# A change to a kernel

A Trainium2 kernel in Tile for eight cores. Each change is traced through the code before it is run; then its result is given, and at the end why.

## The inputs

From the reference program:

~~~python
kernel_name = 'mk_cond_seq_d1_seqx_r4_b30a02'
~~~

The reference program's inputs, by name, type and shape, before any split over the cores:

~~~text
x: bfloat16 [2, 1024, 256]
cond_1024: bfloat16 [2, 256]
L0_cond_norm1_w: bfloat16 [256]
L0_cond_film1_w: bfloat16 [256, 512]
L0_cond_film1_b: bfloat16 [512]
L0_cond_q_w: bfloat16 [256, 256]
L0_cond_q_b: bfloat16 [256]
L0_cond_k_w: bfloat16 [256, 256]
L0_cond_k_b: bfloat16 [256]
L0_cond_v_w: bfloat16 [256, 256]
L0_cond_v_b: bfloat16 [256]
L0_cond_proj_w: bfloat16 [256, 256]
L0_cond_proj_b: bfloat16 [256]
L0_cond_norm2_w: bfloat16 [256]
L0_cond_film2_w: bfloat16 [256, 512]
L0_cond_film2_b: bfloat16 [512]
L0_cond_mlp_w1: bfloat16 [256, 1024]
L0_cond_mlp_b1: bfloat16 [1024]
L0_cond_mlp_w2: bfloat16 [1024, 256]
L0_cond_mlp_b2: bfloat16 [256]
~~~

## The kernel

This version passes the check below.

~~~python
from concourse import bass, mybir
from concourse.libnrt import (
    PhysicalAddress,
    get_dma_mask_from_physical,
    logical_to_physical_core_id,
)
from concourse.masks import make_identity
F32 = mybir.dt.float32
BF16 = mybir.dt.bfloat16
ACT = mybir.ActivationFunctionType
ALU = mybir.AluOpType
AX = mybir.AxisListType
ENG = mybir.EngineType
PRE = "L0_cond_"
def input_shard_spec():
    return {"x": ("core_a", None, None), "cond_1024": ("core_a", None)}
def kernel(tc, ins, outs):
    nc = tc.nc
    out = outs[0]
    x = ins["x"]
    w = {k[len(PRE):]: v for k, v in ins.items() if k.startswith(PRE)}
    cond = ins["cond_1024"]
    with (
        tc.sbuf_pool(name="const", bufs=1) as cp,
        tc.sbuf_pool(name="junk", bufs=6) as jp,
        tc.psum_pool(name="pss", bufs=3) as pss,
        tc.psum_pool(name="psu", bufs=2) as psu,
        tc.psum_pool(name="psm", bufs=3) as psm,
        tc.manual_schedule(),
    ):
        every = cp.tile([128, 2, 7, 256], BF16, name="every")
        groups = [list(range(8))]
        condr = cp.tile([2, 128], BF16, name="condr")
        vecA = cp.tile([6, 128], BF16, name="vecA")
        qbr = cp.tile([2, 128], BF16, name="qbr")
        vecB = cp.tile([16, 128], BF16, name="vecB")
        rowb = cp.tile([128, 2, 256], BF16, name="rowb")
        xr = cp.tile([128, 8, 256], BF16, name="xr")
        own = xr
        wt = {}
        for name, cols in (("q_w", 256), ("k_w", 256), ("v_w", 256), ("proj_w", 256),
                           ("film1_w", 512), ("film2_w", 512), ("mlp_w1", 1024)):
            wt[name] = cp.tile([128, 2, cols], BF16, name=name)
        w2 = cp.tile([128, 8, 256], BF16, name="w2")
        def rows(ap, n):
            return ap[:].rearrange("(r c) -> r c", r=n)
        def wload(eng, name):
            eng.dma_start(out=wt[name][:], in_=w[name][:, :].rearrange("(k p) c -> p k c", p=128))
        wload(nc.scalar, "q_w")
        wload(nc.scalar, "k_w")
        nc.scalar.dma_start(out=condr[:], in_=cond[0, :].rearrange("(r c) -> r c", r=2))
        def film1(eng, half):
            eng.dma_start(out=wt["film1_w"][:, :, half * 256:(half + 1) * 256],
                          in_=w["film1_w"][:, half * 256:(half + 1) * 256].rearrange("(k p) c -> p k c", p=128))
        film1(nc.scalar, 0)
        nc.scalar.preload_act_table_set("natural_log_exp_and_others")
        pid = nc.sync.partition_id()
        for c in range(4):
            nc.sync.dma_start(
                out=xr[:, 2 * c:2 * c + 2, :],
                in_=x[0, bass.ds(((pid + c) % 4) * 256, 256), :].rearrange("(p t) d -> p t d", t=2),
            )
            if c == 1:
                film1(nc.sync, 1)
        wload(nc.sync, "v_w")
        wload(nc.sync, "proj_w")
        wload(nc.sync, "film2_w")
        wload(nc.sync, "mlp_w1")
        nc.sync.dma_start(out=w2[:], in_=w["mlp_w2"][:, :].rearrange("(k p) c -> p k c", p=128))
        wz = cp.tile([128, 512], BF16, name="wz")
        nc.vector.memset(wz[:], 0.0)
        ident = cp.tile([128, 128], BF16, name="ident")
        make_identity(nc, ident[:])
        onec = cp.tile([128, 1], BF16, name="onec")
        nc.vector.memset(onec[:], 1.0)
        epsb = cp.tile([128, 1], F32, name="epsb")
        nc.vector.memset(epsb[:], 1e-6)
        nc.gpsimd.dma_start(out=vecA[2:6, :], in_=rows(w["film1_b"], 4))
        nc.gpsimd.dma_start(out=vecA[0:2, :], in_=rows(w["norm1_w"], 2))
        nc.gpsimd.dma_start(out=qbr[:], in_=rows(w["q_b"], 2))
        def filler(pool, tag):
            p = pool.tile([128, 512], F32, name="wp", tag=tag)
            def fill(n, cols=128):
                for _ in range(n):
                    nc.tensor.matmul(p[:, :cols], lhsT=wz[:, :128], rhs=wz[:, :cols], start=True, stop=True)
            return fill
        with tc.collective(replica_groups=groups, shared_outs=[every[:]], sems=8) as cc:
            nc.gpsimd.dma_start(out=vecB[0:2, :], in_=rows(w["v_b"], 2))
            nc.gpsimd.dma_start(out=vecB[2:4, :], in_=rows(w["norm2_w"], 2))
            nc.gpsimd.dma_start(out=vecB[4:8, :], in_=rows(w["film2_b"], 4))
            nc.gpsimd.dma_start(out=vecB[8:16, :], in_=rows(w["mlp_b1"], 8))
            nc.gpsimd.dma_start(out=rowb[:, 0, :], in_=w["proj_b"][:].partition_broadcast(128))
            nc.gpsimd.dma_start(out=rowb[:, 1, :], in_=w["mlp_b2"][:].partition_broadcast(128))
            mhalf = cp.tile([128, 1], F32, name="mhalf")
            nc.gpsimd.memset(mhalf[:], -0.5)
            def transpose(dst_ps, src):
                nc.tensor.transpose(dst_ps, src, ident[: src.shape[0], : src.shape[0]])
            def columns(src, n, name):
                p = psm.tile([128, n], BF16, name="colp", tag="m")
                transpose(p[:], src[:])
                c = cp.tile([128, n], F32, name=name)
                nc.vector.tensor_copy(c[:], p[:])
                return c
            def wT(name, engine, pool=psm, tag="m"):
                p = pool.tile([128, 2, 256], BF16, name="wtp", tag=tag)
                for k in range(2):
                    for j in range(2):
                        transpose(p[:, k, j * 128:(j + 1) * 128], wt[name][:, j, k * 128:(k + 1) * 128])
                t = cp.tile([128, 2, 256], BF16, name=name + "T")
                engine(t[:], p[:])
                return t
            def merge(l, r, p, d):
                for j in range(2):
                    nc.tensor.matmul(p, lhsT=l[:, j, d * 128:(d + 1) * 128], rhs=r[:, j, :],
                                     start=(j == 0), stop=(j == 1))
            def film_mm(fw, condc, fps=None, cols=range(4)):
                if fps is None:
                    fps = psm.tile([128, 4], F32, name="fps", tag="m")
                for c in cols:
                    for k in range(2):
                        nc.tensor.matmul(fps[:, c:c + 1], lhsT=fw[:, k, c * 128:(c + 1) * 128],
                                         rhs=condc[:, k:k + 1], start=(k == 0), stop=(k == 1))
                return fps
            def film(fps, bias, nw, tag):
                ss = cp.tile([128, 4], F32, name="fss" + tag)
                nc.vector.tensor_tensor(out=ss[:], in0=fps[:], in1=bias, op=ALU.add)
                a = cp.tile([128, 2], F32, name="a" + tag)
                nc.vector.scalar_tensor_tensor(out=a[:], in0=ss[:, 0:2], scalar=1.0, in1=nw,
                                               op0=ALU.add, op1=ALU.mult)
                return a, ss[:, 2:4]
            def matvec(lhs, rhs):
                p = psm.tile([128, 2], F32, name="cps", tag="m")
                for m in range(2):
                    for k in range(2):
                        nc.tensor.matmul(p[:, m:m + 1], lhsT=lhs[:, k, m * 128:(m + 1) * 128],
                                         rhs=rhs[:, k:k + 1], start=(k == 0), stop=(k == 1))
                return p
            def sumsq_dve(dst, src, start=0.0):
                j = jp.tile([128, 256], BF16, name="jd", tag="jd")
                nc.vector.tensor_tensor_reduce(out=j[:], in0=src, in1=src, scale=1.0, scalar=start,
                                               op0=ALU.mult, op1=ALU.add, accum_out=dst)
            def sumsq_act(dst, src):
                j = jp.tile([128, 256], BF16, name="ja", tag="ja")
                nc.scalar.activation(out=j[:], in_=src, func=ACT.Square, accum_out=dst)
            def ln_ms(dst, ss):
                nc.scalar.activation(out=dst, in_=ss, func=ACT.Ln, scale=1.0 / 256, bias=epsb[:])
            def rstd_act(dst, lnv, ss):
                ln_ms(lnv, ss)
                nc.scalar.activation(out=dst, in_=lnv, func=ACT.Exp, scale=-0.5)
            xT = cp.tile([128, 2, 8, 128], BF16, name="xT")
            xn = cp.tile([128, 8, 256], BF16, name="xn")
            ssq = cp.tile([128, 8], F32, name="ssq")
            lnv = cp.tile([128, 8], F32, name="lnv")
            rr = cp.tile([128, 8], F32, name="rr")
            def scale_dve(t):
                nc.vector.tensor_scalar(xn[:, t, :], xr[:, t, :], rr[:, t:t + 1], None, op0=ALU.mult)
            def scale_act(t):
                nc.scalar.activation(out=xn[:, t, :], in_=xr[:, t, :], func=ACT.Copy, scale=rr[:, t:t + 1])
            def rstd_keys(c):
                rstd_act(rr[:, 2 * c:2 * c + 2], lnv[:, 2 * c:2 * c + 2], ssq[:, 2 * c:2 * c + 2])
            def xtrans_mm(c):
                p = psm.tile([128, 2, 2, 128], BF16, name="xtp", tag="m")
                for t in range(2):
                    for d in range(2):
                        transpose(p[:, d, t, :], xn[:, 2 * c + t, d * 128:(d + 1) * 128])
                return p
            def xtrans(c, copy):
                p = xtrans_mm(c)
                copy(xT[:, :, 2 * c:2 * c + 2, :], p[:])
            fill = filler(psu, "u")
            fill(5, 512)
            wqT = wT("q_w", nc.vector.tensor_copy)
            sumsq_act(ssq[:, 0:1], xr[:, 0, :])
            sumsq_dve(ssq[:, 1:2], xr[:, 1, :])
            rstd_keys(0)
            cps = psm.tile([128, 2], BF16, name="condp", tag="m")
            transpose(cps[:], condr[:])
            condc = cp.tile([128, 2], BF16, name="condc")
            nc.vector.tensor_copy(condc[:], cps[:])
            wkT = wT("k_w", nc.vector.tensor_copy)
            vcA = columns(vecA, 6, "vcA")
            fill(5)
            gp = [pss.tile([128, 256], F32, name="gps", tag="s") for d in range(2)]
            fps1 = film_mm(wt["film1_w"], condc, cols=(0, 1))
            merge(wqT, wkT, gp[0][:], 0)
            ssa = cp.tile([128, 2], F32, name="ssa")
            nc.vector.tensor_tensor(out=ssa[:], in0=fps1[:, 0:2], in1=vcA[:, 2:4], op=ALU.add)
            a1 = cp.tile([128, 2], F32, name="a1")
            nc.vector.scalar_tensor_tensor(out=a1[:], in0=ssa[:], scalar=1.0, in1=vcA[:, 0:2],
                                           op0=ALU.add, op1=ALU.mult)
            fps1s = psm.tile([128, 4], F32, name="fps", tag="m")
            film_mm(wt["film1_w"], condc, fps1s, (2, 3))
            merge(wqT, wkT, gp[1][:], 1)
            qbc_ps = psm.tile([128, 2], BF16, name="qbp", tag="m")
            transpose(qbc_ps[:], qbr[:])
            sumsq_act(ssq[:, 2:3], xr[:, 2, :])
            for t in range(2):
                scale_dve(t)
            G = cp.tile([128, 2, 256], BF16, name="G")
            nc.scalar.activation(out=G[:, 0, :], in_=gp[0][:], func=ACT.Copy, scale=a1[:, 0:1])
            s1 = cp.tile([128, 2], F32, name="s1")
            nc.vector.tensor_tensor(out=s1[:], in0=fps1s[:, 2:4], in1=vcA[:, 4:6], op=ALU.add)
            s1b = cp.tile([128, 2], BF16, name="s1b")
            nc.vector.tensor_copy(s1b[:], s1[:])
            qbc = cp.tile([128, 2], F32, name="qbc")
            nc.vector.tensor_copy(qbc[:], qbc_ps[:])
            nc.vector.tensor_scalar(G[:, 1, :], gp[1][:], a1[:, 1:2], None, op0=ALU.mult)
            sumsq_act(ssq[:, 3:4], xr[:, 3, :])
            rstd_keys(1)
            p_x0 = xtrans_mm(0)
            cqp = matvec(wt["q_w"], s1b)
            nc.vector.tensor_copy(xT[:, :, 0:2, :], p_x0[:])
            cq = cp.tile([128, 2], BF16, name="cq")
            nc.vector.tensor_tensor(out=cq[:], in0=cqp[:], in1=qbc[:], op=ALU.add)
            a1s = cp.tile([128, 2], F32, name="a1s")
            nc.vector.tensor_scalar(a1s[:], a1[:], 1.0 / 16, None, op0=ALU.mult)
            fill(6)
            PT = cp.tile([128, 2, 256], BF16, name="PT")
            pps = []
            for e in range(2):
                p = pss.tile([128, 256], F32, name="ptp", tag="s")
                for d in range(2):
                    nc.tensor.matmul(p[:], lhsT=G[:, d, e * 128:(e + 1) * 128], rhs=xT[:, d, 0:2, :],
                                     start=(d == 0), stop=(d == 1))
                pps.append(p)
                if e == 0:
                    gk = matvec(wkT, cq)
            for t in (5, 7):
                sumsq_act(ssq[:, t:t + 1], xr[:, t, :])
            nc.gpsimd.tensor_scalar(xn[:, 3, :], xr[:, 3, :], rr[:, 3:4], None, op0=ALU.mult)
            scale_dve(2)
            sumsq_dve(ssq[:, 6:7], xr[:, 6, :])
            sumsq_dve(ssq[:, 4:5], xr[:, 4, :])
            gcol = cp.tile([128, 2], F32, name="gcol")
            nc.vector.tensor_tensor(out=gcol[:], in0=gk[:], in1=a1s[:], op=ALU.mult)
            nc.scalar.activation(out=PT[:, 0, :], in_=pps[0][:], func=ACT.Identity,
                                 scale=a1s[:, 0:1], bias=gcol[:, 0:1])
            nc.vector.tensor_scalar(PT[:, 1, :], pps[1][:], a1s[:, 1:2], gcol[:, 1:2],
                                    op0=ALU.mult, op1=ALU.add)
            p_wvT = psu.tile([128, 2, 256], BF16, name="wtp", tag="u")
            for k in range(2):
                for j in range(2):
                    transpose(p_wvT[:, k, j * 128:(j + 1) * 128], wt["v_w"][:, j, k * 128:(k + 1) * 128])
            cvp = matvec(wt["v_w"], s1b)
            fill(4)
            xtrans(1, nc.vector.tensor_copy)
            rstd_act(rr[:, 4:8], lnv[:, 4:8], ssq[:, 4:8])
            xres = cp.tile([128, 2, 256], F32, name="xres")
            ownb = cp.tile([128, 2, 256], F32, name="ownb")
            AT = cp.tile([128, 2, 8, 128], BF16, name="AT")
            def score_tile():
                return pss.tile([128, 4, 128], F32, name="sp", tag="s")
            def scores(p, t, h, js=range(4)):
                for j in js:
                    for e in range(2):
                        nc.tensor.matmul(p[:, j, :], lhsT=xT[:, e, 4 * h + j, :], rhs=PT[:, e, t * 128:(t + 1) * 128],
                                         start=(j == 0 and e == 0), stop=(e == 1), skip_group_check=True)
            def exps(p, t, h):
                nc.scalar.activation(out=AT[:, t, 4 * h:4 * h + 4, :], in_=p[:], func=ACT.Exp)
            ups = [None, None]
            def values(t, h, js=None):
                if h == 0:
                    ups[t] = psu.tile([128, 256], F32, name="ups", tag="u")
                p = ups[t]
                for j in js or range(4 * h, 4 * h + 4):
                    for e in range(2):
                        nc.tensor.matmul(p[:, e * 128:(e + 1) * 128], lhsT=xn[:, j, e * 128:(e + 1) * 128], rhs=AT[:, t, j, :],
                                         start=(j == 0 and e == 0), stop=(j == 7), skip_group_check=True)
            def row_sums(t):
                for j in range(8):
                    nc.tensor.matmul(lps[:, t:t + 1], lhsT=AT[:, t, j, :], rhs=onec[:],
                                     start=(t == 0 and j == 0), stop=(j == 7), skip_group_check=True)
            s00 = score_tile()
            scores(s00, 0, 0, range(2))
            vcB = columns(vecB, 16, "vcB")
            scores(s00, 0, 0, range(2, 4))
            scale_dve(4)
            scale_act(5)
            scale_dve(6)
            scale_act(7)
            exps(s00, 0, 0)
            s10 = score_tile()
            scores(s10, 1, 0, range(2))
            cv = cp.tile([128, 2], F32, name="cv")
            nc.vector.tensor_tensor(out=cv[:], in0=cvp[:], in1=vcB[:, 0:2], op=ALU.add)
            cvb = cp.tile([128, 2, 128], BF16, name="cvb")
            nc.gpsimd.tensor_copy(cvb[:], cv[:].unsqueeze(2).to_broadcast([128, 2, 128]))
            for t in range(2):
                nc.gpsimd.tensor_tensor(out=ownb[:, t, :], in0=own[:, t, :], in1=rowb[:, 0, :], op=ALU.add)
            wvT = cp.tile([128, 2, 256], BF16, name="v_wT")
            nc.vector.tensor_copy(wvT[:], p_wvT[:])
            xtrans(2, nc.vector.tensor_copy)
            scores(s10, 1, 0, range(2, 3))
            xtrans(3, nc.vector.tensor_copy)
            wvp = cp.tile([128, 2, 256], BF16, name="wvp")
            def merge_values(d):
                p = psm.tile([128, 256], F32, name="wvpp", tag="m")
                merge(wvT, wt["proj_w"], p[:], d)
                nc.vector.tensor_scalar(wvp[:, d, :], p[:], a1[:, d:d + 1], None, op0=ALU.mult)
            merge_values(0)
            s01 = score_tile()
            scores(s01, 0, 1)
            exps(s01, 0, 1)
            values(0, 0)
            scores(s10, 1, 0, range(3, 4))
            exps(s10, 1, 0)
            fps2 = film_mm(wt["film2_w"], condc)
            merge_values(1)
            a2, s2 = film(fps2, vcB[:, 4:8], vcB[:, 2:4], "2")
            a2r = cp.tile([128, 2], F32, name="a2r")
            nc.vector.tensor_scalar(a2r[:], a2[:], 16.0, None, op0=ALU.mult)
            s11 = score_tile()
            values(0, 1)
            lps = psm.tile([128, 4], F32, name="lps", tag="m")
            row_sums(0)
            cyp = psm.tile([128, 256], F32, name="cyp", tag="m")
            for k in range(2):
                nc.tensor.matmul(cyp[:], lhsT=cvb[:, k, :], rhs=wt["proj_w"][:, k, :], start=(k == 0), stop=(k == 1))
            scores(s11, 1, 1, range(2))
            UT = cp.tile([128, 2, 2, 128], BF16, name="UT")
            rL = cp.tile([128, 2], F32, name="rL")
            x1 = cp.tile([128, 2, 256], F32, name="x1")
            h2T = cp.tile([128, 2, 2, 128], BF16, name="h2T")
            ss2 = cp.tile([128, 2], F32, name="ss2")
            r2 = cp.tile([128, 2], F32, name="r2")
            x1b = cp.tile([128, 2, 256], BF16, name="x1b")
            diag = cp.tile([128, 2, 128], BF16, name="diag")
            g = cp.tile([128, 8, 2, 128], BF16, name="g")
            res = cp.tile([128, 2, 256], BF16, name="res")
            x1p = cp.tile([128, 2, 256], F32, name="x1p")
            def collect(t):
                nc.vector.tensor_copy(UT[:, t], ups[t][:].rearrange("p (a b) -> p a b", a=2))
            def project(t, p):
                for e in range(2):
                    nc.tensor.matmul(p[:, 0:256], lhsT=UT[:, t, e, :], rhs=wvp[:, e, :], start=(e == 0), stop=(e == 1))
            def add_constant(t):
                nc.vector.tensor_tensor(out=xres[:, t, :], in0=cyp[:], in1=ownb[:, t, :], op=ALU.add)
            def add_residual(t, p):
                nc.vector.scalar_tensor_tensor(out=x1[:, t, :], in0=p[:, 0:256], scalar=rL[:, t:t + 1], in1=xres[:, t, :],
                                               op0=ALU.mult, op1=ALU.add)
            def residual(t, p):
                add_residual(t, p)
                sumsq_dve(ss2[:, t:t + 1], x1[:, t, :], 256e-6)
                nc.gpsimd.tensor_tensor(out=r2[:, t:t + 1], in0=ss2[:, t:t + 1], in1=mhalf[:], op=ALU.pow)
            def residual_out(t):
                nc.gpsimd.tensor_tensor(out=x1p[:, t, :], in0=x1[:, t, :], in1=rowb[:, 1, :], op=ALU.add)
            def norm2_copy(t):
                nc.vector.tensor_copy(x1b[:, t, :], x1[:, t, :])
            def norm2_diag(t):
                nc.vector.tensor_scalar(diag[:, t, :], ident[:], r2[:, t:t + 1], None, op0=ALU.mult)
            def norm2(t):
                ps = []
                for d in range(2):
                    p = psm.tile([128, 128], F32, name="x2p", tag="m")
                    nc.tensor.matmul(p[:], lhsT=x1b[:, t, d * 128:(d + 1) * 128], rhs=diag[:, t, :], start=True, stop=True)
                    ps.append(p)
                nc.vector.tensor_scalar(h2T[:, 0, t, :], ps[0][:], a2r[:, 0:1], s2[:, 0:1], op0=ALU.mult, op1=ALU.add)
                nc.scalar.activation(out=h2T[:, 1, t, :], in_=ps[1][:], func=ACT.Identity,
                                     scale=a2r[:, 1:2], bias=s2[:, 1:2])
            def up_bias(i):
                p = pss.tile([128, 4, 128], F32, name="m1p", tag="s")
                nc.scalar.activation(out=p[:], in_=vcB[:, 8 + 4 * i:12 + 4 * i].unsqueeze(2).to_broadcast([128, 4, 128]),
                                     func=ACT.Copy)
                return p
            def up(t, i, p):
                for j in range(4):
                    for d in range(2):
                        c = (i * 4 + j) * 128
                        nc.tensor.matmul(p[:, j, :], lhsT=wt["mlp_w1"][:, d, c:c + 128], rhs=h2T[:, d, t, :],
                                         start=False, stop=(d == 1), skip_group_check=True)
                nc.scalar.activation(out=g[:, 4 * i:4 * i + 4, t, :], in_=p[:], func=ACT.Gelu)
            def down(t, p, js, start, stop):
                for k, j in enumerate(js):
                    nc.tensor.matmul(p[:, 0:256], lhsT=g[:, j, t, :], rhs=w2[:, j, :],
                                     start=start and k == 0, stop=stop and k == len(js) - 1)
            def finish(t, p):
                nc.vector.tensor_tensor(out=res[:, t, :], in0=p[:, 0:256], in1=x1p[:, t, :], op=ALU.add)
            good = cp.tile([128, 2, 2], BF16, name="good")
            count = cp.tile([1, 1], mybir.dt.int32, name="count")
            def redo():
                nc.scalar.preload_act_table_set("natural_log_exp_and_others")
                A = cp.tile([128, 2, 8, 128], BF16, name="A")
                mx = cp.tile([128, 2, 8], F32, name="mx")
                ST = cp.tile([128, 8, 128], F32, name="ST")
                mrow = cp.tile([1, 8, 128], BF16, name="mrow")
                nm = cp.tile([128, 2], F32, name="nm")
                L2 = cp.tile([128, 2, 2], F32, name="L2")
                lnL = cp.tile([128, 2], F32, name="lnL")
                ln2 = cp.tile([128, 1], F32, name="ln2")
                sc = cp.tile([128, 256], F32, name="sc")
                eps256 = cp.tile([128, 1], F32, name="eps256")
                nc.gpsimd.memset(eps256[:], 256e-6)
                room = [psu.tile([128, 512], F32, name="room", tag="u") for h in range(2)]
                def copy(dst, src):
                    nc.scalar.activation(out=dst, in_=src, func=ACT.Copy)
                for t in range(2):
                    for h, p in enumerate(room):
                        p4 = p[:].rearrange("p (a b) -> p a b", a=4)
                        scores(p4, t, h)
                        copy(ST[:, 4 * h:4 * h + 4, :], p4)
                    nc.gpsimd.tensor_reduce(out=mrow[:], in_=ST[:], axis=AX.C, op=ALU.max)
                    for j in range(8):
                        nc.tensor.matmul(room[0][:, j:j + 1], lhsT=mrow[:, j, :], rhs=onec[0:1, :],
                                         start=(j == 0), stop=True, skip_group_check=True)
                    copy(mx[:, t, :], room[0][:, 0:8])
                    for j in range(1, 8):
                        nc.gpsimd.tensor_scalar(mx[:, t, 0:1], mx[:, t, 0:1], mx[:, t, j:j + 1], None, op0=ALU.max)
                    nc.gpsimd.tensor_scalar(nm[:, t:t + 1], mx[:, t, 0:1], -1.0, None, op0=ALU.mult)
                    for h, p in enumerate(room):
                        for e in range(2):
                            nc.tensor.matmul(p[:], lhsT=PT[:, e, t * 128:(t + 1) * 128],
                                             rhs=xT[:, e, 4 * h:4 * h + 4, :], start=(e == 0), stop=(e == 1))
                    for h, p in enumerate(room):
                        nc.scalar.activation(out=A[:, t, 4 * h:4 * h + 4, :], in_=p[:].rearrange("p (a b) -> p a b", a=4),
                                             func=ACT.Exp, bias=nm[:, t:t + 1], accum_out=L2[:, t, h:h + 1])
                    nc.scalar.activation(out=lnL[:, t:t + 1], in_=L2[:, t, 0:1], func=ACT.Ln, bias=L2[:, t, 1:2])
                    nc.scalar.activation(out=rL[:, t:t + 1], in_=lnL[:, t:t + 1], func=ACT.Exp, scale=-1.0)
                    for h, p in enumerate(room):
                        for j in range(4):
                            nc.tensor.matmul(p[:, j * 128:(j + 1) * 128], lhsT=A[:, t, 4 * h + j, :], rhs=ident[:],
                                             start=(j == 0), stop=True, skip_group_check=True)
                        copy(AT[:, t, 4 * h:4 * h + 4, :], p[:].rearrange("p (a b) -> p a b", a=4))
                    for j in range(8):
                        for e in range(2):
                            nc.tensor.matmul(room[0][:, e * 128:(e + 1) * 128], lhsT=xn[:, j, e * 128:(e + 1) * 128],
                                             rhs=AT[:, t, j, :], start=(j == 0 and e == 0), stop=(j == 7), skip_group_check=True)
                    copy(UT[:, t], room[0][:, 0:256].rearrange("p (a b) -> p a b", a=2))
                project(0, room[1])
                nc.scalar.activation(out=sc[:], in_=room[1][:, 0:256], func=ACT.Copy, scale=rL[:, 0:1])
                nc.gpsimd.tensor_tensor(out=x1[:, 0, :], in0=sc[:], in1=xres[:, 0, :], op=ALU.add)
                sumsq_act(ss2[:, 0:1], x1[:, 0, :])
                nc.scalar.activation(out=ln2[:], in_=ss2[:, 0:1], func=ACT.Ln, bias=eps256[:])
                nc.scalar.activation(out=r2[:, 0:1], in_=ln2[:], func=ACT.Exp, scale=-0.5)
                nc.scalar.preload_act_table_set("gelu_and_others")
                copy(x1b[:, 0, :], x1[:, 0, :])
                nc.scalar.activation(out=diag[:, 0, :], in_=ident[:], func=ACT.Copy, scale=r2[:, 0:1])
                for d, p in enumerate(room):
                    nc.tensor.matmul(p[:, 0:128], lhsT=x1b[:, 0, d * 128:(d + 1) * 128], rhs=diag[:, 0, :], start=True, stop=True)
                    nc.scalar.activation(out=h2T[:, d, 0, :], in_=p[:, 0:128], func=ACT.Identity,
                                         scale=a2r[:, d:d + 1], bias=s2[:, d:d + 1])
            def inverse(t):
                nc.vector.reciprocal(rL[:, t:t + 1], lps[:, t:t + 1])
            collect(0)
            inverse(0)
            u00 = up_bias(0)
            u01 = up_bias(1)
            y0 = psm.tile([128, 256], F32, name="yp", tag="m")
            project(0, y0)
            scores(s11, 1, 1, range(2, 4))
            exps(s11, 1, 1)
            nc.scalar.preload_act_table_set("gelu_and_others")
            add_constant(0)
            residual(0, y0)
            norm2_copy(0)
            values(1, 0)
            row_sums(1)
            nc.vector.tensor_scalar(good[:, 0, :], lps[:, 0:2], 1e25, None, op0=ALU.is_le)
            nc.vector.tensor_scalar(good[:, 1, :], lps[:, 0:2], 1e-25, None, op0=ALU.is_ge)
            inverse(1)
            values(1, 1, (4, 5, 6))
            for i in range(4):
                nc.tensor.matmul(lps[0:1, 2:3], lhsT=good[:, i // 2, i % 2:i % 2 + 1], rhs=onec[:],
                                 start=False, stop=(i == 3), skip_group_check=True)
            values(1, 1, (7,))
            fill = filler(psu, "u")
            fill(4)
            nc.vector.tensor_copy(count[:], lps[0:1, 2:3])
            norm2_diag(0)
            collect(1)
            norm2(0)
            fill(6)
            add_constant(1)
            y1 = psm.tile([128, 256], F32, name="yp", tag="m")
            rows_good = nc.values_load(count[:1, :1], engines=[ENG.PE, ENG.Pool, ENG.Activation], min_val=0, max_val=512,
                                       skip_runtime_bounds_check_because="a count of ones")
            with tc.If(rows_good < 512, preferred_fallthrough_block=False):
                redo()
            project(1, y1)
            u11 = up_bias(1)
            up(0, 0, u00)
            up(0, 1, u01)
            residual(1, y1)
            norm2_copy(1)
            norm2_diag(1)
            residual_out(0)
            residual_out(1)
            u10 = up_bias(0)
            d0, d1 = (psu.tile([128, 512], F32, name="m2p", tag="u") for t in range(2))
            down(0, d0, range(4), True, False)
            norm2(1)
            down(0, d0, range(4, 8), False, True)
            finish(0, d0)
            up(1, 1, u11)
            up(1, 0, u10)
            down(1, d1, range(4, 8), True, False)
            down(1, d1, range(4), False, True)
            finish(1, d1)
            oflat = out[:, :, :].rearrange("b n d -> (b n) d").rearrange("(r p t) d -> p t r d", p=128, t=2)
            sets = (((1, 2), (3, 4, 5, 6), (7,)), ((1, 2), (3,), (4,), (5, 6), (7,)))
            first = (0, 3)
            for arm in tc.SwitchCoreId([ENG.Pool, ENG.SP, ENG.Activation], n=128):
                rank = arm.logical % 8
                if rank == 0:
                    cc.wait_entry_barrier(synchronizes=[every[:]])
                    def arrive(t, k):
                        inc = 0
                        for r in sets[t][k]:
                            src = logical_to_physical_core_id(arm.logical + r)
                            inc += get_dma_mask_from_physical(src, arm.pa.phys).bit_count()
                        cc.wait_inc(cc.sems[first[t] + k], inc, acquire=[every[:, t, sets[t][k][0] - 1:sets[t][k][-1]]])
                    def store(eng, t, k):
                        lo, hi = sets[t][k][0], sets[t][k][-1] + 1
                        eng.dma_start(out=oflat[:, t, lo:hi], in_=every[:, t, lo - 1:hi - 1])
                    for t in range(2):
                        for k in range(len(sets[t])):
                            arrive(t, k)
                    nc.sync.dma_start(out=oflat[:, 0, 0], in_=res[:, 0, :])
                    store(nc.sync, 0, 0)
                    store(nc.sync, 0, 1)
                    store(nc.scalar, 0, 2)
                    nc.scalar.dma_start(out=oflat[:, 1, 0], in_=res[:, 1, :])
                    store(nc.sync, 1, 0)
                    store(nc.scalar, 1, 2)
                    store(nc.sync, 1, 3)
                    store(nc.scalar, 1, 1)
                    store(nc.sync, 1, 4)
                else:
                    root = PhysicalAddress.from_phys(logical_to_physical_core_id(arm.logical - rank))
                    mask = get_dma_mask_from_physical(arm.pa.phys, root.phys)
                    for t in range(2):
                        k = [rank in ranks for ranks in sets[t]].index(True)
                        cc.remote_dma(every[:, t, rank - 1], res[:, t, :], remote_sem=cc.sems[first[t] + k], pid=root.pnc,
                                      routing_id=root.rid, dma_engine_mask=mask)
~~~

## The check

Each version is built for the chip and then run in the instruction-level simulator with its race detector on. The run must end, and the outputs must be finite and agree with the reference within bounds. A version can fail by a data race, a semaphore race, a deadlock, NaN or inf, wrong values, a read of memory that it has not written, or a refusal by the build. The simulator fills memory that was never written with NaN and refuses most reads of bytes that still belong to an earlier tile. Tile gives a tile its slot at its first write; tiles of one tag take their slots in the order in which the code first writes them, while other ready work may be reordered; a deadlock over slots is found when the kernel is built.

## Change 1, to the kernel above

~~~diff
--- before.py
+++ after.py
@@ -32,8 +32,8 @@
         groups = [list(range(8))]
         condr = cp.tile([2, 128], BF16, name="condr")
         vecA = cp.tile([6, 128], BF16, name="vecA")
-        qbr = cp.tile([2, 128], BF16, name="qbr")
-        vecB = cp.tile([16, 128], BF16, name="vecB")
+        qbr = cp.tile([4, 128], BF16, name="qbr")
+        vecB = cp.tile([14, 128], BF16, name="vecB")
         rowb = cp.tile([128, 2, 256], BF16, name="rowb")
         xr = cp.tile([128, 8, 256], BF16, name="xr")
         own = xr
@@ -77,7 +77,8 @@
         nc.vector.memset(epsb[:], 1e-6)
         nc.gpsimd.dma_start(out=vecA[2:6, :], in_=rows(w["film1_b"], 4))
         nc.gpsimd.dma_start(out=vecA[0:2, :], in_=rows(w["norm1_w"], 2))
-        nc.gpsimd.dma_start(out=qbr[:], in_=rows(w["q_b"], 2))
+        nc.gpsimd.dma_start(out=qbr[0:2, :], in_=rows(w["q_b"], 2))
+        nc.gpsimd.dma_start(out=qbr[2:4, :], in_=rows(w["v_b"], 2))
         def filler(pool, tag):
             p = pool.tile([128, 512], F32, name="wp", tag=tag)
             def fill(n, cols=128):
@@ -85,10 +86,9 @@
                     nc.tensor.matmul(p[:, :cols], lhsT=wz[:, :128], rhs=wz[:, :cols], start=True, stop=True)
             return fill
         with tc.collective(replica_groups=groups, shared_outs=[every[:]], sems=8) as cc:
-            nc.gpsimd.dma_start(out=vecB[0:2, :], in_=rows(w["v_b"], 2))
-            nc.gpsimd.dma_start(out=vecB[2:4, :], in_=rows(w["norm2_w"], 2))
-            nc.gpsimd.dma_start(out=vecB[4:8, :], in_=rows(w["film2_b"], 4))
-            nc.gpsimd.dma_start(out=vecB[8:16, :], in_=rows(w["mlp_b1"], 8))
+            nc.gpsimd.dma_start(out=vecB[0:2, :], in_=rows(w["norm2_w"], 2))
+            nc.gpsimd.dma_start(out=vecB[2:6, :], in_=rows(w["film2_b"], 4))
+            nc.gpsimd.dma_start(out=vecB[6:14, :], in_=rows(w["mlp_b1"], 8))
             nc.gpsimd.dma_start(out=rowb[:, 0, :], in_=w["proj_b"][:].partition_broadcast(128))
             nc.gpsimd.dma_start(out=rowb[:, 1, :], in_=w["mlp_b2"][:].partition_broadcast(128))
             mhalf = cp.tile([128, 1], F32, name="mhalf")
@@ -123,7 +123,7 @@
                 return fps
             def film(fps, bias, nw, tag):
                 ss = cp.tile([128, 4], F32, name="fss" + tag)
-                nc.vector.tensor_tensor(out=ss[:], in0=fps[:], in1=bias, op=ALU.add)
+                nc.vector.tensor_tensor(out=ss[:], in0=fps, in1=bias, op=ALU.add)
                 a = cp.tile([128, 2], F32, name="a" + tag)
                 nc.vector.scalar_tensor_tensor(out=a[:], in0=ss[:, 0:2], scalar=1.0, in1=nw,
                                                op0=ALU.add, op1=ALU.mult)
@@ -168,7 +168,8 @@
                 p = xtrans_mm(c)
                 copy(xT[:, :, 2 * c:2 * c + 2, :], p[:])
             fill = filler(psu, "u")
-            fill(5, 512)
+            fill(4, 512)
+            fill(3)
             wqT = wT("q_w", nc.vector.tensor_copy)
             sumsq_act(ssq[:, 0:1], xr[:, 0, :])
             sumsq_dve(ssq[:, 1:2], xr[:, 1, :])
@@ -177,8 +178,11 @@
             transpose(cps[:], condr[:])
             condc = cp.tile([128, 2], BF16, name="condc")
             nc.vector.tensor_copy(condc[:], cps[:])
+            p_vcA = psm.tile([128, 6], BF16, name="colp", tag="m")
+            transpose(p_vcA[:], vecA[:])
+            vcA = cp.tile([128, 6], F32, name="vcA")
+            nc.vector.tensor_copy(vcA[:], p_vcA[:])
             wkT = wT("k_w", nc.vector.tensor_copy)
-            vcA = columns(vecA, 6, "vcA")
             fill(5)
             gp = [pss.tile([128, 256], F32, name="gps", tag="s") for d in range(2)]
             fps1 = film_mm(wt["film1_w"], condc, cols=(0, 1))
@@ -191,7 +195,7 @@
             fps1s = psm.tile([128, 4], F32, name="fps", tag="m")
             film_mm(wt["film1_w"], condc, fps1s, (2, 3))
             merge(wqT, wkT, gp[1][:], 1)
-            qbc_ps = psm.tile([128, 2], BF16, name="qbp", tag="m")
+            qbc_ps = psm.tile([128, 4], BF16, name="qbp", tag="m")
             transpose(qbc_ps[:], qbr[:])
             sumsq_act(ssq[:, 2:3], xr[:, 2, :])
             for t in range(2):
@@ -202,7 +206,7 @@
             nc.vector.tensor_tensor(out=s1[:], in0=fps1s[:, 2:4], in1=vcA[:, 4:6], op=ALU.add)
             s1b = cp.tile([128, 2], BF16, name="s1b")
             nc.vector.tensor_copy(s1b[:], s1[:])
-            qbc = cp.tile([128, 2], F32, name="qbc")
+            qbc = cp.tile([128, 4], F32, name="qbc")
             nc.vector.tensor_copy(qbc[:], qbc_ps[:])
             nc.vector.tensor_scalar(G[:, 1, :], gp[1][:], a1[:, 1:2], None, op0=ALU.mult)
             sumsq_act(ssq[:, 3:4], xr[:, 3, :])
@@ -211,7 +215,7 @@
             cqp = matvec(wt["q_w"], s1b)
             nc.vector.tensor_copy(xT[:, :, 0:2, :], p_x0[:])
             cq = cp.tile([128, 2], BF16, name="cq")
-            nc.vector.tensor_tensor(out=cq[:], in0=cqp[:], in1=qbc[:], op=ALU.add)
+            nc.vector.tensor_tensor(out=cq[:], in0=cqp[:], in1=qbc[:, 0:2], op=ALU.add)
             a1s = cp.tile([128, 2], F32, name="a1s")
             nc.vector.tensor_scalar(a1s[:], a1[:], 1.0 / 16, None, op0=ALU.mult)
             fill(6)
@@ -242,11 +246,20 @@
                 for j in range(2):
                     transpose(p_wvT[:, k, j * 128:(j + 1) * 128], wt["v_w"][:, j, k * 128:(k + 1) * 128])
             cvp = matvec(wt["v_w"], s1b)
-            fill(4)
+            cv = cp.tile([128, 2], F32, name="cv")
+            nc.vector.tensor_tensor(out=cv[:], in0=cvp[:], in1=qbc[:, 2:4], op=ALU.add)
+            cvb = cp.tile([128, 2, 128], BF16, name="cvb")
+            nc.gpsimd.tensor_copy(cvb[:], cv[:].unsqueeze(2).to_broadcast([128, 2, 128]))
             xtrans(1, nc.vector.tensor_copy)
+            small = psm.tile([128, 20], F32, name="small", tag="m")
+            film_mm(wt["film2_w"], condc, small[:, 16:20])
+            nc.tensor.matmul(small[:, 0:14], lhsT=vecB[:], rhs=ident[:14, :14], start=True, stop=True)
+            cyp = psm.tile([128, 256], F32, name="cyp", tag="m")
+            for k in range(2):
+                nc.tensor.matmul(cyp[:], lhsT=cvb[:, k, :], rhs=wt["proj_w"][:, k, :], start=(k == 0), stop=(k == 1))
             rstd_act(rr[:, 4:8], lnv[:, 4:8], ssq[:, 4:8])
             xres = cp.tile([128, 2, 256], F32, name="xres")
-            ownb = cp.tile([128, 2, 256], F32, name="ownb")
+            cyb = cp.tile([128, 256], F32, name="cyb")
             AT = cp.tile([128, 2, 8, 128], BF16, name="AT")
             def score_tile():
                 return pss.tile([128, 4, 128], F32, name="sp", tag="s")
@@ -271,27 +284,31 @@
                     nc.tensor.matmul(lps[:, t:t + 1], lhsT=AT[:, t, j, :], rhs=onec[:],
                                      start=(t == 0 and j == 0), stop=(j == 7), skip_group_check=True)
             s00 = score_tile()
-            scores(s00, 0, 0, range(2))
-            vcB = columns(vecB, 16, "vcB")
-            scores(s00, 0, 0, range(2, 4))
+            scores(s00, 0, 0)
             scale_dve(4)
             scale_act(5)
             scale_dve(6)
-            scale_act(7)
+            scale_dve(7)
+            vcB = cp.tile([128, 20], F32, name="vcB")
+            nc.vector.tensor_copy(vcB[:, 0:14], small[:, 0:14])
+            nc.vector.tensor_copy(vcB[:, 16:20], small[:, 16:20])
             exps(s00, 0, 0)
             s10 = score_tile()
             scores(s10, 1, 0, range(2))
-            cv = cp.tile([128, 2], F32, name="cv")
-            nc.vector.tensor_tensor(out=cv[:], in0=cvp[:], in1=vcB[:, 0:2], op=ALU.add)
-            cvb = cp.tile([128, 2, 128], BF16, name="cvb")
-            nc.gpsimd.tensor_copy(cvb[:], cv[:].unsqueeze(2).to_broadcast([128, 2, 128]))
-            for t in range(2):
-                nc.gpsimd.tensor_tensor(out=ownb[:, t, :], in0=own[:, t, :], in1=rowb[:, 0, :], op=ALU.add)
             wvT = cp.tile([128, 2, 256], BF16, name="v_wT")
             nc.vector.tensor_copy(wvT[:], p_wvT[:])
             xtrans(2, nc.vector.tensor_copy)
-            scores(s10, 1, 0, range(2, 3))
             xtrans(3, nc.vector.tensor_copy)
+            scores(s10, 1, 0, range(2, 4))
+            exps(s10, 1, 0)
+            cyc = cp.tile([128, 256], F32, name="cyc")
+            nc.scalar.activation(out=cyc[:], in_=cyp[:], func=ACT.Copy)
+            nc.gpsimd.tensor_tensor(out=cyb[:], in0=cyc[:], in1=rowb[:, 0, :], op=ALU.add)
+            for t in range(2):
+                nc.gpsimd.tensor_tensor(out=xres[:, t, :], in0=own[:, t, :], in1=cyb[:], op=ALU.add)
+            a2, s2 = film(vcB[:, 16:20], vcB[:, 2:6], vcB[:, 0:2], "2")
+            a2r = cp.tile([128, 2], F32, name="a2r")
+            nc.vector.tensor_scalar(a2r[:], a2[:], 16.0, None, op0=ALU.mult)
             wvp = cp.tile([128, 2, 256], BF16, name="wvp")
             def merge_values(d):
                 p = psm.tile([128, 256], F32, name="wvpp", tag="m")
@@ -302,21 +319,12 @@
             scores(s01, 0, 1)
             exps(s01, 0, 1)
             values(0, 0)
-            scores(s10, 1, 0, range(3, 4))
-            exps(s10, 1, 0)
-            fps2 = film_mm(wt["film2_w"], condc)
             merge_values(1)
-            a2, s2 = film(fps2, vcB[:, 4:8], vcB[:, 2:4], "2")
-            a2r = cp.tile([128, 2], F32, name="a2r")
-            nc.vector.tensor_scalar(a2r[:], a2[:], 16.0, None, op0=ALU.mult)
             s11 = score_tile()
             values(0, 1)
             lps = psm.tile([128, 4], F32, name="lps", tag="m")
             row_sums(0)
-            cyp = psm.tile([128, 256], F32, name="cyp", tag="m")
-            for k in range(2):
-                nc.tensor.matmul(cyp[:], lhsT=cvb[:, k, :], rhs=wt["proj_w"][:, k, :], start=(k == 0), stop=(k == 1))
-            scores(s11, 1, 1, range(2))
+            scores(s11, 1, 1)
             UT = cp.tile([128, 2, 2, 128], BF16, name="UT")
             rL = cp.tile([128, 2], F32, name="rL")
             x1 = cp.tile([128, 2, 256], F32, name="x1")
@@ -333,8 +341,6 @@
             def project(t, p):
                 for e in range(2):
                     nc.tensor.matmul(p[:, 0:256], lhsT=UT[:, t, e, :], rhs=wvp[:, e, :], start=(e == 0), stop=(e == 1))
-            def add_constant(t):
-                nc.vector.tensor_tensor(out=xres[:, t, :], in0=cyp[:], in1=ownb[:, t, :], op=ALU.add)
             def add_residual(t, p):
                 nc.vector.scalar_tensor_tensor(out=x1[:, t, :], in0=p[:, 0:256], scalar=rL[:, t:t + 1], in1=xres[:, t, :],
                                                op0=ALU.mult, op1=ALU.add)
@@ -359,7 +365,7 @@
                                      scale=a2r[:, 1:2], bias=s2[:, 1:2])
             def up_bias(i):
                 p = pss.tile([128, 4, 128], F32, name="m1p", tag="s")
-                nc.scalar.activation(out=p[:], in_=vcB[:, 8 + 4 * i:12 + 4 * i].unsqueeze(2).to_broadcast([128, 4, 128]),
+                nc.scalar.activation(out=p[:], in_=vcB[:, 6 + 4 * i:10 + 4 * i].unsqueeze(2).to_broadcast([128, 4, 128]),
                                      func=ACT.Copy)
                 return p
             def up(t, i, p):
@@ -442,14 +448,12 @@
                 nc.vector.reciprocal(rL[:, t:t + 1], lps[:, t:t + 1])
             collect(0)
             inverse(0)
+            y0 = psm.tile([128, 256], F32, name="yp", tag="m")
+            project(0, y0)
             u00 = up_bias(0)
             u01 = up_bias(1)
-            y0 = psm.tile([128, 256], F32, name="yp", tag="m")
-            project(0, y0)
-            scores(s11, 1, 1, range(2, 4))
             exps(s11, 1, 1)
             nc.scalar.preload_act_table_set("gelu_and_others")
-            add_constant(0)
             residual(0, y0)
             norm2_copy(0)
             values(1, 0)
@@ -469,7 +473,6 @@
             collect(1)
             norm2(0)
             fill(6)
-            add_constant(1)
             y1 = psm.tile([128, 256], F32, name="yp", tag="m")
             rows_good = nc.values_load(count[:1, :1], engines=[ENG.PE, ENG.Pool, ENG.Activation], min_val=0, max_val=512,
                                        skip_runtime_bounds_check_because="a count of ones")
~~~

### Trace

**Step 1. Hunks in order.**
- `qbr` grows to [4,128] and `vecB` shrinks to [14,128]. `v_b` moves from `vecB` to `qbr[2:4]`, and the `vecB` rows shift down by two.
- `film` takes `in0=fps` instead of `fps[:]`.
- The first fill becomes `fill(4, 512)` and `fill(3)`. The `vcA` block moves ahead of `wkT` (tag "m").
- `qbc_ps` and `qbc` become [128,4]; `cq` reads `qbc[:, 0:2]`.
- `fill(4)` goes. `cv`, `cvb`, a new `small` [128,20] and `cyp` (both tag "m") come before the second `rstd_act`. `ownb` becomes `cyb`.
- `s00` is scored in one call, tile 7 is scaled on VectorE, and `vcB` comes from `small`.
- `s10` is completed and exponentiated earlier. `cyc`, `cyb`, `xres`, `a2`, `s2` and `a2r` are made before `merge_values(0)`.
- The old `fps2`, `cyp` and `add_constant` go. `s11` is scored whole. `up_bias` indexes from 6. `y0` precedes `up_bias`.

**Step 2. Do the new row numbers agree with every reader?**
Writers: `vecB[0:2]` norm2_w, `vecB[2:6]` film2_b, `vecB[6:14]` mlp_b1, which is 2+4+8=14 rows, all covered.
Readers: `film(vcB[:, 16:20], vcB[:, 2:6], vcB[:, 0:2], "2")` takes bias and norm weight from the right columns. `vcB[:, 6 + 4 * i:10 + 4 * i]` gives 6:10 for i=0 and 10:14 for i=1.
`qbr[0:2]` holds q_b and `qbr[2:4]` holds v_b. `cq` adds columns 0:2 and `cv` adds `qbc[:, 2:4]`. No reader of the old numbering is left.

**Step 3. Does the transposing matmul produce columns?**
`matmul(small[:, 0:14], lhsT=vecB[:], rhs=ident[:14, :14])` computes lhsT.T @ rhs: [14,128].T times [14,14] is [128,14], and element (m,n) is vecB[n,m]. Both operands are bf16 and start at partition 0; the output is fp32 in PSUM. Multiplying by one and adding zeros keeps the value exact.
The `qbr` transpose has a bf16 output of 4 elements per partition, unit step and even count, so its pairs fill whole words.

**Step 4. Do the groups in `small` destroy each other?**
`film_mm(wt["film2_w"], condc, small[:, 16:20])` runs c=0: k=0 start, k=1 add into column 16; then c=1 into 17, and so on to c=3 into 19. Each start clears the bits of the bank, but the earlier column's pair is already finished.
The Trainium skill, on its PSUM page, says `first_mm` clears bits and not data. The last matmul therefore clears bits for columns 16:20 and leaves their sums, and writes 0:14. Nothing accumulates there afterwards.
Columns 14:16 are never written. The copies read `small[:, 0:14]` and `small[:, 16:20]`, and no line reads `vcB[:, 14:16]`. The gap stays unread.

**Step 5. Tag "m", three slots, in first-write order.**
1 wqT, 2 condp, 3 p_vcA, 4 wkT, 5 fps1, 6 fps1s, 7 qbp, 8 p_x0, 9 cqp, 10 gk, 11 cvp, 12 xtp(1), 13 small, 14 cyp, 15 xtp(2), 16 xtp(3), 17 wvpp(0), 18 wvpp(1), 19 lps, 20 y0, 21 and 22 x2p, 23 y1.
First trips: 4 needs the `wqT` copy, which VectorE has before `condc`, `vcA` and the `wkT` copy. 5 needs `condc`, 6 needs the `vcA` copy.
Middle: 13 needs gk freed by `gcol`, which precedes on VectorE. 14 needs cvp freed by `cv`, and its own operand `cvb` also needs `cv`. VectorE reaches `cv` after `gcol` and `PT[:, 1]`, neither of which depends on `small` or `cyp`. 15 needs the xtp(1) copy, which follows `cv` and waits only on earlier transposes.
16 needs `small` freed. The two `vcB` copies stand before `wvT` and the xT copies on VectorE, and wait only on matmuls already issued by TensorE. 17 needs `cyp` freed by `cyc` on ScalarE.

**Step 6. Could `cyc` wait on something behind 17?**
ScalarE order: `rstd_act`, `scale_act(5)`, `exps(s00)`, `exps(s10)`, `cyc`, then `exps(s01)`. `exps(s10, 1, 0)` needs `scores(s10, 1, 0, range(2, 4))`, which TensorE has before `merge_values(0)`. Those scores need xT tiles 2 and 3, from `xtrans(1)`. The chain never reaches `merge_values(0)`, so no cycle.
Last trips: 18 and 19 follow copied transposes. 20 needs the `wvp` write for d=0. 21 takes wvpp(1)'s slot; 22 needs lps freed. Its last reader is `nc.vector.tensor_copy(count[:], lps[0:1, 2:3])`, earlier than `norm2_diag(0)`. 23 needs a released slot; y0 is consumed by `residual(0, y0)`.

**Step 7. Tags "s" and "u".**
"s": gp0, gp1, ptp0, ptp1, s00, s10, s01, s11, u00, u01, u11, u10. s11 takes s00's slot after `exps(s00)`. u00 and u01 take the slots of s10 and s01, whose exps stand before both `up_bias` calls on ScalarE. `exps(s11)` after them waits on scores issued before `project(0, y0)`, so TensorE never waits on u00 there.
"u": the first wp ends with `fill(6)`, p_wvT is copied before `values(1, 0)`, and ups[0] is collected before the second filler. Removing `fill(4)` removes only writes.

**Step 8. Does seeding by `up_bias` still find its bits set?**
`up` uses `start=False` over a ScalarE write. The Trainium skill says ScalarE does not change the bits, so the earlier scores must have set them. s10 starts only at j=0,e=0; its split is now 0:2 and 2:4, covering 512 columns. s01 and s11 also cover all four j with one start. u10 reuses a bank already fully set. The seed is added to.

**Step 9. Is `xres` the same number, and written in time?**
`cyp` repeats one row, since `cvb` broadcasts `cv` along its columns. Before: `cyp + (own + proj_b)`. Now: `cyb = cyc + rowb[:, 0]` and `xres = own + cyb`, for t=0 and 1. Only fp32 rounding order differs.
Pool reads `cyc`, `rowb`, `own` and `cyb`, all SBUF, so its lack of PSUM access is respected. `add_residual` and the redo path read `xres` after these writes. Every producer and consumer is a tracked tile access, which Tile orders with semaphores.

**Step 10. Remaining operands.**
`film` gets an access pattern, and all its inputs are in SBUF starting at partition 0. `scale_dve(7)` needs `rr[:, 7:8]`, written by the `rstd_act` before it. `cv` has one PSUM input. `film2_w` and `proj_w` are loaded on the sync queue and waited for at the matmul. `ownb` and `add_constant` have no remaining caller. `cyc` and `cyb` take 2 KiB per partition, as `ownb` did.

**Step 11. Weighing.**
No fault was found. The riskiest new access is `small`, where two kinds of group share a bank and a slot that `xtrans(3)` later needs. It is closed by starts clearing bits only and by `nc.vector.tensor_copy(vcB[:, 16:20], small[:, 16:20])` standing before the xT copies. The forecast is that the version passes; the residual risk lies in slot order.

Verdict before the run: it passes the check (chance of passing: 90 in 100).

### Result

The version passed the check.

## Why change 1 passed

A near version deadlocked:

~~~text
concourse.bass_interp.DeadlockException: Deadlock detected!
Tile xtp_360 (needed by I-361, InstMatmult from kernel.py::97) is waiting for a slot of tag 'm' of pool 'psm' (bufs=3); all of that tag's slots are held by colp_346, cyp_329, fps_320.
If the tiles on a line above must be live at the same time, raise bufs= for their tag or give some of them another tag.
Core 0, ins I-362, InstMatmult from kernel.py::97 deadlocked waiting for instruction I-361, InstMatmult from kernel.py::97 to start in instruction I-362
Core 0, ins I-363, InstMatmult from kernel.py::97 deadlocked waiting for instruction I-362, InstMatmult from kernel.py::97 to start in instruction I-363
[cut]
~~~

From that version to this one:

~~~diff
--- before.py
+++ after.py
@@ -124,5 +124,5 @@
             def film(fps, bias, nw, tag):
                 ss = cp.tile([128, 4], F32, name="fss" + tag)
-                nc.vector.tensor_tensor(out=ss[:], in0=fps[:], in1=bias, op=ALU.add)
+                nc.vector.tensor_tensor(out=ss[:], in0=fps, in1=bias, op=ALU.add)
                 a = cp.tile([128, 2], F32, name="a" + tag)
                 nc.vector.scalar_tensor_tensor(out=a[:], in0=ss[:, 0:2], scalar=1.0, in1=nw,
@@ -252,5 +252,7 @@
             nc.gpsimd.tensor_copy(cvb[:], cv[:].unsqueeze(2).to_broadcast([128, 2, 128]))
             xtrans(1, nc.vector.tensor_copy)
-            fps2 = film_mm(wt["film2_w"], condc)
+            small = psm.tile([128, 20], F32, name="small", tag="m")
+            film_mm(wt["film2_w"], condc, small[:, 16:20])
+            nc.tensor.matmul(small[:, 0:14], lhsT=vecB[:], rhs=ident[:14, :14], start=True, stop=True)
             cyp = psm.tile([128, 256], F32, name="cyp", tag="m")
             for k in range(2):
@@ -284,10 +286,11 @@
             s00 = score_tile()
             scores(s00, 0, 0)
-            p_vcB = psm.tile([128, 14], BF16, name="colp", tag="m")
-            transpose(p_vcB[:], vecB[:])
             scale_dve(4)
             scale_act(5)
             scale_dve(6)
             scale_dve(7)
+            vcB = cp.tile([128, 20], F32, name="vcB")
+            nc.vector.tensor_copy(vcB[:, 0:14], small[:, 0:14])
+            nc.vector.tensor_copy(vcB[:, 16:20], small[:, 16:20])
             exps(s00, 0, 0)
             s10 = score_tile()
@@ -304,7 +307,5 @@
             for t in range(2):
                 nc.gpsimd.tensor_tensor(out=xres[:, t, :], in0=own[:, t, :], in1=cyb[:], op=ALU.add)
-            vcB = cp.tile([128, 14], F32, name="vcB")
-            nc.vector.tensor_copy(vcB[:], p_vcB[:])
-            a2, s2 = film(fps2, vcB[:, 2:6], vcB[:, 0:2], "2")
+            a2, s2 = film(vcB[:, 16:20], vcB[:, 2:6], vcB[:, 0:2], "2")
             a2r = cp.tile([128, 2], F32, name="a2r")
             nc.vector.tensor_scalar(a2r[:], a2[:], 16.0, None, op0=ALU.mult)
~~~

The easiest place to break is tag `m`, with three slots, around `xtrans(2)`. Two long-lived tiles, the new `small` and the moved `cyp`, are now written before it. `cyp` is released only by `cyc`, which ScalarE runs after `exps(s10, 1, 0)`, and those scores stand behind `xtrans(2)` and `xtrans(3)` on TensorE. That leaves two slots for the transposes.

They stay available because film2's sums and the vector columns share one tile, and because the two `nc.vector.tensor_copy(vcB[...], small[...])` lines empty it before VectorE reaches the xT copies. At `xtrans(2)`, the slot of `xtrans(1)` is also free once its copy has run.

The near version held three tiles there: `fps2`, `cyp` and `p_vcB` (`fps_320`, `cyp_329` and `colp_346`: `cyp` is the only tile of its name, and `p_vcB` is the only `colp` tile after it). `fps2` was released by `film` and `p_vcB` by the `vcB` copy, both after the xT copies in VectorE's order. The waiting `xtp_360` is that of `xtrans(2)`, the tag's next tile after `p_vcB`. All three releases thus lay behind the blocked transpose.

The deciding rule comes from the message: every slot of the tag was held by a tile whose release could not come first. Sharing `small`'s bank is safe by the PSUM page: a start clears bits, not data, and no later matmul accumulates into columns 16 to 19.

On a chip. No chip run of this version is shown, and a pass in the simulator leaves that open.

The trace in hindsight. The forecast was right. Step 5 decided it, through the slot of `xtrans(1)`, which its copy frees for `xtrans(2)`; step 6 added the `cyc` chain, though it leaves out that the `s10` scores also queue behind `xtrans(2)` and `xtrans(3)`.

Step 1 is false in "before the second `rstd_act`": two `rstd_keys` calls precede it, so it is the third call. Step 5 is false in "17 needs `cyp` freed": any released slot serves, and the copies of `xtrans(2)` and `xtrans(3)` release theirs too. "16 needs `small` freed" and "22 needs lps freed" are too narrow in the same way: the slot of `xtrans(2)` after its copy would serve 16, and that of `y0` after `residual(0, y0)` would serve 22. Its list also stops at 23; `norm2(1)` writes two more `x2p` tiles, 24 and 25.

The result settles the slot-order doubt of step 11 for the build.

To carry over. When PSUM tiles are moved earlier in a tag with few slots, count those still unreleased at each later first write, and check that a releasing instruction stands ahead of the blocked work on its engine.
